# A change to a kernel

A Trainium2 kernel in raw Bass. Each change is traced through the code before it is run; then its result is given, and at the end why.

## The inputs

From the reference program:

~~~python
kernel_name = 'mk_vit_tower_cls_d1_tok_img768_r4_f1ec3d'
~~~

The reference program's inputs, by name, type and shape:

~~~text
x: float32 [64, 3, 96, 96]
cls_tok: float32 [1, 1, 192]
L0_tok_W: float32 [192, 768]
L0_tok_b: float32 [192]
L0_attn_qkv_w: float32 [576, 192]
L0_attn_qkv_b: float32 [576]
L0_attn_ln_g: float32 [192]
L0_attn_ln_b: float32 [192]
L0_ffn_f_know: float32 [128, 192, 128]
L0_ffn_r_know: float32 [128, 128, 192]
L0_ffn_W_fk: float32 [192, 64]
L0_ffn_b_fk: float32 [64]
L0_ffn_W_rk: float32 [192, 64]
L0_ffn_b_rk: float32 [64]
L0_ffn_emb_fk: float32 [128, 64]
L0_ffn_emb_rk: float32 [128, 64]
~~~

## The kernel

This version passes the check below. Parts that the changes do not touch are left out, as marked.

~~~python
import numpy as np
import concourse.bass as bass
from concourse import mybir
from contextlib import ExitStack
F32 = mybir.dt.float32
BF16 = mybir.dt.bfloat16
I32 = mybir.dt.int32
U32 = mybir.dt.uint32
ALU = mybir.AluOpType
ACT = mybir.ActivationFunctionType
AX = mybir.AxisListType
BATCH, CH, IMG, PATCH = 64, 3, 96, 16
HP = IMG // PATCH
TOK = HP * HP + 1
D = 192
DH = D // 2
HEADS, HD = 12, 16
HEADS_PER_QUAD = 4
QUADS = HEADS // HEADS_PER_QUAD
# ... lines 20 to 23 left out
G_IMG = 8
GROUPS = BATCH // G_IMG
RING_USES = 6
TILES = G_IMG // 2
SPAN = 64 + TOK
PAD = TOK + 2
SUB = G_IMG // 2 * CH * HP
LINE = PATCH * IMG
VG = 3
VGROUPS = HEADS // VG
VW = HD + 1
EXPERTS, RANK, DS, TOPK = 128, 128, 64, 4
TOKENS = BATCH * TOK
ROWS = 128
# ... lines 38 to 41 left out
EARLY = (GROUPS - 1) * G_IMG * TOK // ROWS
# ... lines 43 to 49 left out
def tower(nc, x, cls_tok, tok_w, tok_b, qkv_w, qkv_b, ln_g, ln_b,
          f_know, r_know, w_fk, b_fk, w_rk, b_rk, emb_fk, emb_rk, out):
    ctx = ExitStack()
    with ctx:
# ... lines 54 to 58 left out
        bank = [ctx.enter_context(nc.psum_tensor(f"bank{i}", [128, 512], F32)) for i in range(8)]
        h2_dram = nc.dram_tensor("h2_dram", [PTOK, D], F32, kind="Internal").ap()
        wide_dram = nc.dram_tensor("wide_dram", [SLOTS, D], F32, kind="Internal").ap()
        mid_dram = nc.dram_tensor("mid_dram", [SLOTS, RANK], F32, kind="Internal").ap()
        ident = sb("ident", [128, 128])
        ones = sb("ones", [128, 128])
        before = sb("before", [128, 128], BF16)
        after = sb("after", [128, 128], BF16)
# ... lines 67 to 79 left out
        qk_scale = sb("qk_scale", [128, 2])
# ... lines 81 to 85 left out
        w_qkT = sb("w_qkT", [DH, 2, 2 * D])
# ... lines 87 to 91 left out
        qk_bias = sb("qk_bias", [128, 2 * QUADS])
# ... lines 93 to 140 left out
        xnT = sb("xnT", [DH, 2, G_IMG, TOK])
        xnT_rep = sb("xnT_rep", [DH, 2 * G_IMG, VG, TOK])
        qk_pad = sb("qk_pad", [128, 2 * QUADS * G_IMG, PAD])
        qk_sum = sb("qk_sum", [128, 2 * QUADS * G_IMG, TOK])
# ... lines 145 to 200 left out
        ring_filled = sem("ring_filled")
        ring_emptied = sem("ring_emptied")
        queries_filled = sem("queries_filled")
        queries_padded = sem("queries_padded")
        keys_padded = sem("keys_padded")
# ... lines 206 to 220 left out
        h_ready = sem("h_ready")
        res_ready = sem("res_ready")
        res_used = sem("res_used")
        xn_ready = sem("xn_ready")
        xn_transposed = sem("xn_transposed")
        xnT_copied = sem("xnT_copied")
        sums_ready = sem("sums_ready")
        cat_ready = sem("cat_ready")
        quad_ready = sem("quad_ready")
        v_filled = sem("v_filled")
        v_masked = sem("v_masked")
# ... lines 232 to 235 left out
        pT_copied = sem("pT_copied")
# ... lines 237 to 280 left out
        def _(sp):
            sp.sem_inc(stored, 1)
            for i in range(2):
                sp.sem_inc(comb_out[1][i], 1)
            sp.dma_start(lines[0][:], lines_view[0:SUB, :]).then_inc(lines_loaded[0], 16)
            sp.dma_start(lines[1][:], lines_view[SUB:2 * SUB, :]).then_inc(lines_loaded[1], 16)
            n = 0
            sp.dma_start(tok_nat[:], tok_w.rearrange("(c p) k -> p c k", p=DH)).then_inc(tok_loaded, 16)
            for dst, src in (
# ... lines 290 to 300 left out
                sp.dma_start(dst, src, allow_slow_non_contiguous=True).then_inc(w_loaded, 16)
                n += 1
            sp.wait_ge(w_loaded, 16 * n)
            for a in range(2):
                sp.dma_start(tok_bias[64 * a:64 * a + 1, :], cls_tok[0]).then_inc(cls_loaded, 16)
            sp.wait_ge(consts, 1)
            sp.dma_start(h2_dram[TOKENS:PTOK, :], zeros[0:PTOK - TOKENS, 0:D]).then_inc(zeroed, 16)
            def zero_slots(g):
                for dram, width in ((wide_dram, D), (mid_dram, RANK)):
                    k = SLOTS * width // 128 // ZW // GROUPS
                    view = dram.rearrange("(p r) d -> p (r d)", p=128).rearrange("p (k z) -> p k z", z=ZW)
                    sp.dma_start(view[:, bass.ds(g * k, k), :], zeros[:, None, :].to_broadcast([128, k, ZW]))\
                      .then_inc(zeroed, 16)
            def store_group(g):
                sp.wait_ge(h2_ready, TILES * (g + 1))
                for a in range(2):
                    rows = h2_dram[bass.ds(g * G_IMG * TOK, G_IMG * TOK), :]
                    view = rows.rearrange("(t a n) d -> n t a d", a=2, n=TOK)
                    sp.dma_start(view[:, :, a, :], h2[64 * a:64 * a + TOK]).then_inc(stored, 16)
            def load_lines(g1):
                for s in range(2):
                    sp.wait_ge(patches_ready, 2 * (g1 - 1) + s + 1)
# ... lines 323 to 334 stand in the diff
            zero_slots(GROUPS - 1)
            store_group(GROUPS - 1)
            sp.wait_ge(h2r_loaded, 16)
            sp.wait_ge(stored, 32 * GROUPS + 1)
            sp.wait_ge(zeroed, 16 * (1 + 2 * GROUPS))
            sp.dma_start(h2r[:, EARLY:, :], h2_tiles[:, EARLY:, :]).then_inc(h2r_loaded, 16)
            def expert_loads(layer, filled):
                src = (wide_dram, mid_dram)[layer]
                width = (D, RANK)[layer]
                used = sp.value_load(steps_used[0:1, layer:layer + 1], min_val=1, max_val=STEPS)
# ... lines 345 to 350 left out
                def load_rows(s, r):
                    rows = src[bass.ds((s * RING + r) * (SB * ROWS), SB * ROWS), :]
                    sp.dma_start(xs[r][:, :, 0:width], rows.rearrange("(k p) d -> p k d", p=ROWS))\
                      .then_inc(xs_loaded[layer][r], 16)
                def load_weights(experts, r):
                    for k in range(SB):
                        e = experts[r * SB + k]
                        if layer == 0:
                            sp.dma_start(fw[r][0:DH, k, :], f_view[bass.ds(e * DH, DH), :])\
                              .then_inc(fw_loaded[0][r], 16)
                        else:
                            sp.dma_start(fw[r][:, k, 0:D], r_view[bass.ds(e * RANK, RANK), :])\
# ... lines 363 to 366 left out
                for i in range(2):
                    sp.wait_ge(filled[i], 64 * (PAIRS + (1 - i)))
                for r in range(RING):
                    load_rows(0, r)
                with sp.Fori(0, STEPS - 1) as s, sp.If(s + 1 < used):
                    experts = owners(s + 1)
                    for r in range(RING):
                        sp.wait_ge(y_filled[layer], 2 * (s * RING + r) + 2 + 2 * RING)
                        load_rows(s + 1, r)
                        load_weights(experts, r)
            sp.wait_ge(plan_ev, 4)
            expert_loads(0, scattered)
            sp.wait_ge(comb_ready[0], 1)
            expert_loads(1, comb_out[0])
            def store_out(t, i, n):
                sp.wait_ge(comb_ready[1], t + 1)
                sp.dma_start(out[bass.ds(t * ROWS, n), :], comb[i][0:n, :]).then_inc(comb_out[1][i], 16)
            with sp.Fori(0, PAIRS) as p:
# ... lines 385 to 387 left out
            for i in range(2):
                sp.wait_ge(comb_out[1][i], 16 * (PAIRS + (1 - i)) + 1)
        @block.gpsimd
        def _(pool):
            step = [0]
            def link(ins):
                step[0] += 1
                ins.then_inc(pool_step, 1)
# ... lines 396 to 425 left out
            def regroup(g1, s):
                pool.wait_ge(lines_loaded[s], 16 * (g1 + 1))
                take(pool)
                if not (isinstance(g1, int) and g1 == 0):
                    pool.wait_ge(ring_filled, RING_USES * (g1 - 1) + 2 * s + 2)
                    take(pool)
                for half in range(HALVES):
                    w = LINE // HALVES
                    src = lines[s][:, half * w:(half + 1) * w].rearrange("q (r w c) -> q w r c", r=8, c=PATCH)
# ... lines 435 to 470 stand in the diff
                take(pool)
                for e in range(TOPK):
                    pool.indirect_dma_start(wide_dram, bass.IndirectOffsetOnAxis(ap=slot_now[i][:, e:e + 1], axis=0),
                                            x2t[i][:], None).then_inc(scattered[i], 16)
            with pool.Fori(0, PAIRS) as p:
                for i in range(2):
                    scatter_x2(2 * p + i, i)
            scatter_x2(PAIRED, 0)
            def expert_rows(layer):
                width = (RANK, D)[layer]
                used = pool.value_load(steps_used[0:1, layer:layer + 1], min_val=1, max_val=STEPS)
                with pool.Fori(0, STEPS) as s, pool.If(s < used):
# ... lines 483 to 507 left out
            with pool.Fori(0, PAIRS) as p:
# ... lines 509 to 515 left out
            with pool.Fori(0, PAIRS) as p:
# ... lines 517 to 522 left out
        def _(pe):
# ... lines 524 to 530 left out
            def filled(ins):
                fills[0] += 1
                ins.then_inc(setup_ps, 1)
# ... lines 534 to 557 left out
            def projection_biases():
                b = room()
                pe.wait_ge(setup_ev, 13)
                for n in range(QUADS):
                    cols = slice(n * 128, (n + 1) * 128)
                    for j in range(2):
                        pe.matmul(b[:, n:n + 1], w_qkT[:, j, cols], b_col[:, j:j + 1], start=j == 0, stop=False)
                    last = pe.matmul(b[:, n:n + 1], qk_brow[0:1, cols], ones[0:1, 0:1], start=False, stop=True)
# ... lines 566 to 571 left out
            def router():
# ... lines 573 to 577 left out
                pe.wait_ge(ring_emptied, 2 + 4)
# ... lines 579 to 590 left out
            def to_pixels(g1, u0, s):
                pe.wait_ge(patches_ready, 2 * g1 + s + 1)
                for half in range(HALVES):
                    u = 2 * s + half
                    pe.wait_ge(ring_emptied, u0 + u + 1)
                    cols = bank[u % 2][:, 0:HP * SUB].rearrange("p (k b c y v) -> p k v b c y", k=CH, b=4, c=CH, y=HP)
                    for w in range(HP):
                        last = pe.transpose(cols[:, w % CH, w // CH], patches[s][:, half, w, :], ident[0:SUB, 0:SUB])
                    last.then_inc(ring_filled, 1)
            def embed(g1, j, first):
                f, t = divmod(j, 2)
# ... lines 602 to 608 stand in the diff
                                     pixT[:, half, c, 2 * j:2 * j + 2, :].rearrange("p a n -> p (a n)"),
# ... lines 610 to 641 stand in the diff
                                         w_vT[:, j, :], start=j == 0, stop=j == 1)
                    if t == 1:
                        last.then_inc(v_filled, 1)
            def scores(g, j):
                if j == 0:
                    pe.wait_ge(quad_ready, g + 1)
                    pe.wait_ge(cat_ready, 2 * g + 4)
                pe.wait_ge(scores_read, TILES * g + j + 1)
                b = bank[4 + 2 * (j % 2)]
                for a in range(2):
                    for i in range(QUADS):
                        w = HEADS_PER_QUAD * TOK
                        last = pe.matmul(b[64 * a:64 * a + TOK, i * w:(i + 1) * w], qk[:, i, 2 * j + a, :],
                                         k_quad[:, i * G_IMG + 2 * j + a].rearrange("p a b -> p (a b)"),
                                         start=True, stop=True)
                last.then_inc(scores_done, 1)
            def turn(g, j):
                pe.wait_ge(probs_ready, TILES * g + j + 1)
                pe.wait_ge(pT_copied, TILES * g + j + 1)
# ... lines 661 to 665 left out
            def attend(g, j):
                pe.wait_ge(pT_copied, TILES * g + j + 2)
                pe.wait_ge(o_read, TILES * g + j + 1)
                if j == 0:
                    pe.wait_ge(v_masked, 4 * (g + 1))
                for a in range(2):
                    for v in range(VGROUPS):
                        last = pe.matmul(bank[3][64 * a:64 * a + TOK, 256 + v * VG * VW:256 + (v + 1) * VG * VW],
                                         probsT[:, j % 2, v, 64 * a:64 * a + TOK],
                                         vals[:, 2 * j + a, v].rearrange("p a b -> p (a b)"),
# ... lines 676 to 702 stand in the diff
            pe.wait_ge(w_loaded, 16 * 12)
            projection_weights()
            for s in range(2):
                to_pixels(0, 0, s)
            projection_biases()
            for j in range(TILES):
                embed(0, j, True)
# ... lines 710 to 718 stand in the diff
            pe.matmul(bank[4][:, 0:256], zeros_bf[:, 0:128], zeros_bf[:], start=True, stop=False,
                      skip_group_check=True)
            def route_transpose(t, i):
                pe.wait_ge(x2t_ready, t + 1)
                pe.wait_ge(x2T_copied, t + 1)
                for j in range(2):
                    last = pe.transpose(bank[i][0:DH, j * ROWS:(j + 1) * ROWS], x2t[i][:, j * DH:(j + 1) * DH],
# ... lines 726 to 752 left out
            with pe.Fori(0, PAIRS - 1) as p:
# ... lines 754 to 772 left out
            def experts(layer):
# ... lines 774 to 778 left out
                def transposed(s, n):
# ... lines 780 to 783 left out
                    for j in range(parts):
                        src = xs[r][:, k, j:D:2] if layer == 0 else xs[r][:, k, 0:RANK]
                        last = pe.transpose(bank[n % 2][0:kp, j * ROWS:(j + 1) * ROWS], src, ident[:])
                    last.then_inc(filled_, 1)
                transposed(0, 0)
                with pe.Fori(0, STEPS) as s, pe.If(s < used):
                    for n in range(BODY):
# ... lines 791 to 801 left out
                        dst = bank[2 + (n // 2) % 2][:, (k % 2) * 256:(k % 2) * 256 + width]
                        for j in range(parts):
                            w = fw[r][0:kp, k, j * 128:(j + 1) * 128] if layer == 0 else fw[r][:, k, 0:D]
                            last = pe.matmul(dst, xsT[n % 2][0:kp, j * ROWS:(j + 1) * ROWS], w,
# ... lines 806 to 811 left out
        def _(act):
            act.sem_inc(ring_emptied, 2)
            act.sem_inc(pT_copied, 1)
# ... lines 815 to 819 left out
            for a, n, w in ((pixT[:].rearrange("p a b c d -> p (a b c) d"), HALVES * CH * G_IMG, 64),
                            (qk_pad[:], 2 * QUADS * G_IMG, PAD)):
                act.activation(a, zeros[:, None, 0:w].to_broadcast([128, n, w]), ACT.Copy)\
                   .then_inc(cleared, 1)
            act.wait_ge(cleared, 2)
            def pixels(g1, u0):
                for u in range(4):
                    s, half = divmod(u, 2)
                    act.wait_ge(ring_filled, u0 + u + 1)
                    if u == 0 and not (isinstance(g1, int) and g1 == 0):
                        act.wait_ge(patch_done, 2 * g1)
# ... lines 831 to 861 stand in the diff
                    last = act.activation(k_quad[:, :, hh, :], qk[:, QUADS:].rearrange("p i m n -> p (i m) n"),
                                          ACT.Copy, scale=head_rows[:, hh:hh + 1])
                last.then_inc(quad_ready, 1)
            def exps(g, j):
                act.wait_ge(scores_read, TILES * g + j + 3)
                p = probs[:, j % 2].rearrange("p a b -> p (a b)")
                act.activation(p, p, ACT.Exp).then_inc(probs_ready, 1)
            def copy_pT(g, j):
                act.wait_ge(p_transposed, TILES * g + j + 3)
# ... lines 871 to 893 stand in the diff
                   .then_inc(x2T_copied, 1)
            def route_exp(t, i):
                act.wait_ge(nmax_ready, t + 1)
                for r in range(2):
                    act.activation(escr[i][:, r, :], logit[i][:, r, :], ACT.Exp, bias=nmax[i][:, r:r + 1],
                                   accum_out=zsum[i][:, r:r + 1])
                    last = act.activation(etop[i][:, r, :], top8[i][:, r, 0:TOPK], ACT.Exp,
                                          bias=nmax[i][:, r:r + 1])
# ... lines 902 to 906 left out
            def route_x2(t, i):
                act.wait_ge(x2T_filled, t + 1)
                act.activation(x2t[i][:], h2r[:, bass.ds(t, 1), :].rearrange("p t d -> p (t d)"), ACT.Identity,
                               bias=nb2[:, bass.ds(t, 1)], scale=rs2[:, bass.ds(t, 1)]).then_inc(x2t_ready, 1)
# ... lines 911 to 924 left out
            with act.Fori(0, PAIRS - 2) as p:
# ... lines 926 to 932 left out
            def experts(layer):
                cols = (256, 128)[layer]
                kp = (DH, RANK)[layer]
                used = act.value_load(steps_used[0:1, layer:layer + 1], min_val=1, max_val=STEPS)
                with act.Fori(0, STEPS) as s, act.If(s < used):
                    for n in range(BODY):
                        act.wait_ge(t_filled[layer], s * BODY + n + 1)
                        act.activation(xsT[n % 2][0:kp, 0:cols], bank[n % 2][0:kp, 0:cols], ACT.Copy)\
# ... lines 941 to 945 left out
        def _(dve):
            step = [0]
            def link(ins):
                step[0] += 1
                ins.then_inc(dve_step, 1)
                dve.wait_ge(dve_step, step[0])
            dve.sem_inc(cat_ready, 2)
# ... lines 953 to 958 left out
            def root_guess(y, a, steps):
                dve.tensor_scalar(y.bitcast(I32), a.bitcast(I32), -0.5, float(0x5f3759df), ALU.mult, ALU.add)\
                   .then_inc(steps, 1)
            def root_newton(y, a, t, steps, n, i):
# ... lines 963 to 967 left out
                dve.scalar_tensor_tensor(y, t, 1.5, y, ALU.add, ALU.mult).then_inc(steps, 1)
# ... lines 969 to 982 left out
            link(dve.scalar_tensor_tensor(qk_scale[:, 0:1], neigh[:], -SCALE * BETA, tmp_col[:], ALU.mult, ALU.add))
            link(dve.memset(qk_scale[:, 1:2], 1.0))
# ... lines 985 to 993 left out
            for c in range(6):
                b = got()
                for j in range(2):
                    dst = w_qkT[:, j, c * DH:(c + 1) * DH] if c < 4 else w_vT[:, j, (c - 4) * DH:(c - 3) * DH]
                    last = dve.tensor_copy(dst, b[0:DH, j * DH:(j + 1) * DH])
# ... lines 999 to 1003 left out
            link(dve.tensor_reduce(emb_n2[:], emb_sq[:], axis=AX.X, op=ALU.add))
# ... lines 1005 to 1007 left out
            link(dve.tensor_scalar(emb_n1[:], emb_n1[:], 1e-8, None, ALU.add))
# ... lines 1009 to 1012 left out
            for c in range(2):
                for parity in range(2):
                    last = dve.tensor_copy(qk_bias[64 * c:64 * c + 64, parity:2 * QUADS:2],
                                           b[64 * parity:64 * parity + 64, 0:QUADS])
            link(last)
            for q in range(2):
                n = slice(q * QUADS, (q + 1) * QUADS)
                last = dve.tensor_scalar(qk_bias[:, n], qk_bias[:, n], qk_scale[:, q:q + 1], None, ALU.mult)
# ... lines 1021 to 1023 left out
            for j in range(2):
                dve.tensor_scalar(w_qkT[:, j, :], w_qkT[:, j, :], g_col[:, j:j + 1], None, ALU.mult)
                dve.tensor_scalar(w_vT[:, j, :], w_vT[:, j, :], g_col[:, j:j + 1], None, ALU.mult)
            dve.wait_ge(consts, 3)
            for m in range(G_IMG):
# ... lines 1029 to 1036 left out
            def embedded(g1, f):
                dve.wait_ge(patch_done, 2 * g1 + f + 1)
                if f == 0 and not (isinstance(g1, int) and g1 == 0):
                    dve.wait_ge(res_ready, g1)
                dve.tensor_tensor(h[:, 2 * f:2 * f + 2, :],
                                  bank[2 + 3 * f][0:SPAN, 0:2 * D].rearrange("p (t d) -> p t d", t=2),
                                  tok_bias[:, None, :].to_broadcast([SPAN, 2, D]), ALU.add).then_inc(h_ready, 1)
                dve.wait_ge(h_ready, 2 * g1 + f + 1)
                take(dve)
                for j in range(2 * f, 2 * f + 2):
                    last = dve.bn_stats(st[:, j, :], h[:, j, :])
                if f == 1:
                    last.then_inc(st_ready, 1)
            def variance(g1):
                dve.wait_ge(st_ready, 3 * g1 + 1)
                take(dve)
                for j in range(TILES):
                    last = dve.bn_aggr(mv[:, j, :], st[:, j, :])
                last.then_inc(st_ready, 1)
                dve.wait_ge(st_ready, 3 * g1 + 2)
                dve.tensor_scalar(va[:], mv[:, :, 1], 1 + LN_EPS, LN_EPS * LN_EPS, ALU.mult, ALU.add).then_inc(st_ready, 1)
                dve.wait_ge(st_ready, 3 * (g1 + 1))
                root_guess(rr[:], va[:], rr_step)
            def newton(g1, i):
                root_newton(rr[:], va[:], rt[:], rr_step, ROOT * g1, i)
            def normalise(g1):
                dve.wait_ge(rr_step, ROOT * (g1 + 1))
                for j in range(TILES):
                    if j == 0 and not (isinstance(g1, int) and g1 == 0):
                        dve.wait_ge(xn_transposed, 2 * g1)
                    dve.tensor_scalar(xn[:, j, :], h[:, j, :], mv[:, j, 0:1], rr[:, j:j + 1],
                                      ALU.subtract, ALU.mult).then_inc(xn_ready, 1)
            def values(g, f):
                mask = head_mask[:, None, :, 0:HD].to_broadcast([VG * TOK, 2 * VGROUPS, VG, HD])
                dve.wait_ge(v_filled, 4 * g + f + 1)
                src = bank[2 + 3 * (f % 2)][0:VG * TOK, 0:2 * D]
                dve.tensor_tensor(vals[:, 2 * f:2 * f + 2].rearrange("p m a b c -> p (m a) b c")[:, :, :, 0:HD],
                                  src.rearrange("p (a b c) -> p a b c", b=VG, c=HD), mask, ALU.mult)\
                   .then_inc(v_masked, 1)
            def cat(g, k):
                n = QUADS * G_IMG
                q = 1 - k
                dve.wait_ge(sums_ready, 2 * g + k + 1)
                dve.scalar_tensor_tensor(
                    qk[:, q * QUADS:(q + 1) * QUADS].rearrange("p a b c -> p (a b) c"),
                    qk_sum[:, q * n:(q + 1) * n, :], neigh[:, 0:1], qk_pad[:, q * n:(q + 1) * n, 1:1 + TOK],
                    ALU.mult, ALU.add).then_inc(cat_ready, 1)
            def softmax_in(g, j):
                b = bank[4 + 2 * (j % 2)]
                dve.wait_ge(scores_done, TILES * g + j + 1)
                s = b[0:SPAN, 0:HEADS * TOK].rearrange("p (a b) -> p a b", b=TOK)
                dve.tensor_reduce(smax[:, j % 2, :], s, axis=AX.X, op=ALU.max).then_inc(smax_ready, 1)
                dve.wait_ge(smax_ready, TILES * g + j + 1)
                dve.wait_ge(p_transposed, TILES * g + j + 1)
                dve.tensor_tensor(probs[:, j % 2], s, smax[:, j % 2, :, None].to_broadcast([SPAN, HEADS, TOK]),
                                  ALU.subtract).then_inc(scores_read, 1)
            def finish(g, j):
                dve.wait_ge(pv_done, TILES * g + j + 1)
                o = bank[3][0:SPAN, 256:256 + HEADS * VW].rearrange("p (a b) -> p a b", b=VW)
                dve.reciprocal(rsum[:], o[:, :, HD]).then_inc(fin_step, 1)
                dve.wait_ge(fin_step, TILES * g + j + 1)
                dve.tensor_tensor(att[:], o[:, :, 0:HD], rsum[:, :, None].to_broadcast([SPAN, HEADS, HD]),
                                  ALU.mult).then_inc(o_read, 1)
                dve.wait_ge(o_read, TILES * g + j + 2)
# ... lines 1101 to 1103 left out
                dve.tensor_tensor(h2[:, j, :], att[:].rearrange("p a b -> p (a b)"), h_res[:, j, :], ALU.add)\
                   .then_inc(h2_ready, 1)
                if j == TILES - 1:
                    dve.wait_ge(h2_ready, TILES * (g + 1))
                    dve.sem_inc(res_used, 1)
            def queries(g):
                dve.wait_ge(queries_filled, g + 1)
                for m in range(2):
                    src = bank[7][64 * m:64 * m + 64, 0:G_IMG * TOK].rearrange("p (i n) -> p i n", n=TOK)
                    for c in range(2):
                        half = slice(64 * c, 64 * c + 64)
# ... lines 1115 to 1155 stand in the diff
            def token_factors(lo, hi, part):
                dve.wait_ge(st2_ready, hi)
                for t in range(lo, hi):
                    last = dve.bn_aggr(mv2[:, t, :], st2[:, t, :])
                last.then_inc(va2_step, 1)
                dve.wait_ge(va2_step, 2 * part + 1)
                dve.tensor_scalar(va2[:, lo:hi], mv2[:, lo:hi, 1], LN_EPS, None, ALU.add).then_inc(va2_step, 1)
# ... lines 1163 to 1166 left out
            embedded(0, 0)
            embedded(0, 1)
            b = got()
            dve.tensor_copy(embT[:].rearrange("p r d -> p (r d)"), b[0:DS, 0:256]).then_inc(setup_ev, 1)
            variance(0)
            for i in range(3):
                newton(0, i)
            normalise(0)
            b = got()
# ... lines 1176 to 1184 stand in the diff
                                         rs2[:, bass.ds(t, 1)], ALU.subtract, ALU.mult)
            def route_top(t, i, weigh):
                dve.wait_ge(logit_filled, t + 1)
                dve.wait_ge(exp_done, t + 1)
                dve.tensor_tensor(logit[i][:].rearrange("p r n -> p (r n)"), bank[2 + i][:, 0:256], r_bias[:],
                                  ALU.add).then_inc(logit_ready, 1)
                if weigh:
# ... lines 1192 to 1218 left out
            def weight_sum(t, i):
                dve.wait_ge(exp_done, t + 3)
                dve.tensor_reduce(s4[i][:], etop[i][:], axis=AX.X, op=ALU.add).then_inc(wt_step, 1)
            def weight_den(t, i):
                dve.wait_ge(wt_step, 4 * t + 1)
                dve.scalar_tensor_tensor(den[i][:], zsum[i][:], 1e-8, s4[i][:], ALU.mult, ALU.add).then_inc(wt_step, 1)
# ... lines 1225 to 1234 left out
            token_stats(EARLY, TTILES)
            token_factors(EARLY, TTILES, 1)
            with dve.Fori(0, PAIRS - 1) as p:
# ... lines 1238 to 1246 left out
            link(dve.tensor_reduce(cum[:], diag[:], axis=AX.X, op=ALU.add))
            link(dve.tensor_scalar(cnt_i[:], cum[:], float(ROWS - 1), None, ALU.add))
# ... lines 1249 to 1268 left out
            link(dve.tensor_reduce(steps_f[:], step_has[:], axis=AX.X, op=ALU.add))
            dve.tensor_copy(steps_used[:], steps_f[:]).then_inc(plan_ev, 1)
            def slot(t, i, k):
                dve.tensor_tensor(srank[i][:], rank[:, bass.ds(t, 1), :].rearrange("p a b -> p (a b)"), base_b[:],
                                  ALU.add).then_inc(slot_step, 1)
# ... lines 1274 to 1284 left out
                if not (isinstance(k, int) and k == 0):
# ... lines 1286 to 1290 left out
            with dve.Fori(0, PAIRS - 1) as p:
# ... lines 1292 to 1294 left out
            def combine(layer, t, i, k):
# ... lines 1296 to 1298 left out
                for e in range(TOPK):
                    we = w[:, layer * TOPK + e:layer * TOPK + e + 1]
                    g = gat[i][:, e, 0:width]
                    if e == 0 and layer == 0:
                        ins = dve.tensor_scalar(acc[i][:, 0, 0:width], g, we, None, ALU.mult)
                    else:
                        prev = h2r[:, bass.ds(t, 1), :].rearrange("p t d -> p (t d)") if e == 0 else acc[i][:, (e - 1) % 2, 0:width]
                        dst = comb[i][:, 0:width] if e == TOPK - 1 else acc[i][:, e % 2, 0:width]
                        if e == TOPK - 1:
                            if layer == 1:
                                dve.wait_ge(comb_out[1][i], 16 * (k - 1) + 1)
                            elif not (isinstance(k, int) and k == 1):
# ... lines 1311 to 1313 left out
                        ins = dve.scalar_tensor_tensor(dst, g, we, prev, ALU.mult, ALU.add)
                    if e < TOPK - 1:
                        ins.then_inc(comb_step[layer], 1)
                        dve.wait_ge(comb_step[layer], (TOPK - 1) * t + e + 1)
                    else:
                        ins.then_inc(comb_ready[layer], 1)
# ... lines 1320 to 1322 left out
            def tiles(layer):
# ... lines 1324 to 1328 left out
                with dve.Fori(0, PAIRS - 2) as p:
# ... lines 1330 to 1336 left out
            def experts(layer):
                width = (RANK, D)[layer]
                used = dve.value_load(steps_used[0:1, layer:layer + 1], min_val=1, max_val=STEPS)
                def step(s):
                    for q in range(BODY // 2):
                        r = q // 2
                        dve.wait_ge(y_filled[layer], s * (BODY // 2) + q + 1 + 2 * RING)
                        if q % 2 == 0 and not isinstance(s, int):
                            dve.wait_ge(y_stored[layer][r], 16 * s)
                        src = bank[2 + q % 2][:].rearrange("p (k w) -> p k w", k=2)[:, :, 0:width]
                        dve.tensor_copy(os_[r][:, 2 * (q % 2):2 * (q % 2) + 2, 0:width], src)\
                           .then_inc(y_copied[layer], 1)
                step(0)
                with dve.Fori(0, STEPS - 1) as s, dve.If(s + 1 < used):
# ... lines 1351 to 1371 left out
~~~

## The check

Each version is built for the chip and then run in the instruction-level simulator with its race detector on. The run must end, and the outputs must be finite and agree with the reference within bounds. A version can fail by a data race, a semaphore race, a deadlock, NaN or inf, wrong values, a read of memory that it has not written, or a refusal by the build. The simulator fills memory that was never written with NaN and refuses most reads of bytes that still belong to an earlier tile.

## Change 1, to the kernel above

~~~diff
--- before.py
+++ after.py
@@ -323,12 +323,14 @@
                     row = g1 * (2 * SUB) + s * SUB
                     sp.dma_start(lines[s][:], lines_view[bass.ds(row, SUB), :]).then_inc(lines_loaded[s], 16)
             load_lines(1)
-            with sp.Fori(0, GROUPS - 2) as g:
-                load_lines(g + 2)
+            load_lines(2)
+            with sp.Fori(0, GROUPS - 3) as g:
+                load_lines(g + 3)
                 zero_slots(g)
                 store_group(g)
-            zero_slots(GROUPS - 2)
-            store_group(GROUPS - 2)
+            for g in (GROUPS - 3, GROUPS - 2):
+                zero_slots(g)
+                store_group(g)
             h2_tiles = h2_dram.rearrange("(t p) d -> p t d", p=ROWS)
             sp.wait_ge(stored, 32 * (GROUPS - 1) + 1)
             sp.dma_start(h2r[:, 0:EARLY, :], h2_tiles[:, 0:EARLY, :]).then_inc(h2r_loaded, 16)
@@ -435,36 +437,46 @@
                     dst = patches[s][:, half].rearrange("q w (r c) -> q w r c", c=PATCH)
                     last = pool.tensor_copy(dst, src)
                 last.then_inc(patches_ready, 1)
-            def group(g, more):
+            def sums(g, k):
+                n = QUADS * G_IMG
+                q = 1 - k
+                if k == 0:
+                    pool.wait_ge(keys_padded, g + 1)
+                else:
+                    pool.wait_ge(ring_emptied, 2 + 4 + RING_USES * g + 2)
+                    pool.wait_ge(queries_padded, g + 1)
+                pool.wait_ge(cat_ready, 2 * g + k + 1)
+                v = qk_pad[:, q * n:(q + 1) * n, :]
+                pool.tensor_tensor(qk_sum[:, q * n:(q + 1) * n, :], v[:, :, 0:TOK], v[:, :, 2:PAD],
+                                   ALU.add).then_inc(sums_ready, 1)
+            def residual(g):
                 pool.wait_ge(h_ready, 2 * (g + 1))
                 pool.wait_ge(res_used, g + 1)
                 pool.tensor_tensor(h_res[:], h[:], v_bias[:, None, :].to_broadcast([SPAN, TILES, D]),
                                    ALU.add).then_inc(res_ready, 1)
-                n = QUADS * G_IMG
-                for k in range(2):
-                    q = 1 - k
-                    if k == 0:
-                        pool.wait_ge(keys_padded, g + 1)
-                    else:
-                        pool.wait_ge(ring_emptied, 2 + 4 + RING_USES * g + 2)
-                        pool.wait_ge(queries_padded, g + 1)
-                    pool.wait_ge(cat_ready, 2 * g + k + 1)
-                    v = qk_pad[:, q * n:(q + 1) * n, :]
-                    pool.tensor_tensor(qk_sum[:, q * n:(q + 1) * n, :], v[:, :, 0:TOK], v[:, :, 2:PAD],
-                                       ALU.add).then_inc(sums_ready, 1)
-                if more > 1:
+            def group(g, more):
+                if more > 0:
+                    sums(g + 1, 0)
+                    sums(g + 1, 1)
+                    residual(g + 1)
+                if more > 2:
                     for s in range(2):
-                        regroup(g + 2, s)
+                        regroup(g + 3, s)
             for s in range(2):
                 regroup(0, s)
             head_masks()
             for s in range(2):
                 regroup(1, s)
             routing_constants()
-            with pool.Fori(0, GROUPS - 2) as g:
-                group(g, 2)
+            residual(0)
+            sums(0, 0)
+            sums(0, 1)
+            for s in range(2):
+                regroup(2, s)
+            with pool.Fori(0, GROUPS - 3) as g:
+                group(g, 3)
+            group(GROUPS - 3, 2)
             group(GROUPS - 2, 1)
-            group(GROUPS - 1, 0)
             pool.wait_ge(zeroed, 16 * (1 + 2 * GROUPS))
             def scatter_x2(t, i):
                 pool.wait_ge(slot_ready, t + 1)
@@ -602,7 +614,7 @@
                 if j == 0:
                     pe.wait_ge(ring_emptied, RING_USES * g1 + 4 + 2)
                 if t == 0 and not first:
-                    pe.wait_ge(v_masked, 4 * g1 - 1 + f)
+                    pe.wait_ge(xnT_copied, 2 * (g1 - 1) + f + 1)
                 for kt in range(CH * HALVES):
                     c, half = divmod(kt, HALVES)
                     last = pe.matmul(bank[2 + 3 * f][:, t * D:(t + 1) * D],
@@ -610,32 +622,38 @@
                                      tok_wT[:, kt, :], start=kt == 0, stop=kt == CH * HALVES - 1)
                 if t == 1:
                     last.then_inc(patch_done, 1)
-            def project(g):
+            def turn_xn(g):
                 for j in range(TILES):
                     f, t = divmod(j, 2)
                     pe.wait_ge(xn_ready, TILES * g + j + 1)
+                    if t == 0 and not (isinstance(g, int) and g == 0):
+                        pe.wait_ge(v_masked, 4 * g - 1 + f)
                     for k in range(2):
                         last = pe.transpose(bank[2 + 3 * f][0:DH, k * 256 + t * 128:k * 256 + t * 128 + SPAN],
                                             xn[:, j, k * DH:(k + 1) * DH], ident[0:SPAN, 0:SPAN])
                     if t == 1:
                         last.then_inc(xn_transposed, 1)
-                pe.wait_ge(xnT_copied, 2 * (g + 1))
-                for n in range(QUADS):
-                    cols = slice((QUADS - 1 - n) * 128, (QUADS - n) * 128)
-                    if n < 2:
-                        pe.wait_ge(ring_emptied, 4 + RING_USES * g + n + 1)
-                    else:
-                        pe.wait_ge(pT_copied, TILES * g + 1)
-                    dst = (bank[0], bank[1], bank[7])[n]
-                    for j in range(2):
-                        last = pe.matmul(dst[:, 0:G_IMG * TOK], w_qkT[:, j, cols],
-                                         xnT[:, j].rearrange("p i n -> p (i n)"), start=j == 0, stop=j == 1)
-                    last.then_inc(ring_filled if n < 2 else queries_filled, 1)
+            def project(g, n):
+                cols = slice((QUADS - 1 - n) * 128, (QUADS - n) * 128)
+                if n == 0:
+                    pe.wait_ge(xnT_copied, 2 * (g + 1))
+                if n < 2:
+                    pe.wait_ge(ring_emptied, 4 + RING_USES * g + n + 1)
+                else:
+                    pe.wait_ge(pT_copied, TILES * g + 1)
+                dst = (bank[0], bank[1], bank[7])[n]
+                for j in range(2):
+                    last = pe.matmul(dst[:, 0:G_IMG * TOK], w_qkT[:, j, cols],
+                                     xnT[:, j].rearrange("p i n -> p (i n)"), start=j == 0, stop=j == 1)
+                last.then_inc(ring_filled if n < 2 else queries_filled, 1)
+            def project_values(g, embedding):
                 pe.wait_ge(rep_ready, g + 1)
                 for m in range(G_IMG):
                     f, t = divmod(m, 2)
                     if t == 0 and f >= 2:
                         pe.wait_ge(v_masked, 4 * g + f - 1)
+                    elif t == 0 and embedding:
+                        pe.wait_ge(h_ready, 2 * (g + 1) + f + 1)
                     for j in range(2):
                         last = pe.matmul(bank[2 + 3 * (f % 2)][0:VG * TOK, t * D:(t + 1) * D],
                                          xnT_rep[:, j * G_IMG + m].rearrange("p r n -> p (r n)"),
@@ -676,27 +694,35 @@
                                          start=True, stop=True)
                 last.then_inc(pv_done, 1)
             def attention(g, more):
-                project(g)
-                if more:
-                    to_pixels(g + 1, 4 + RING_USES * g + 2, 0)
+                ring = 4 + RING_USES * (g + 1) + 2
                 scores(g, 0)
                 scores(g, 1)
-                if more:
-                    to_pixels(g + 1, 4 + RING_USES * g + 2, 1)
-                    for j in range(TILES - 1):
-                        embed(g + 1, j, False)
+                if more > 0:
+                    turn_xn(g + 1)
                 turn(g, 0)
+                if more > 0:
+                    project(g + 1, 0)
                 scores(g, 2)
-                if more:
-                    embed(g + 1, TILES - 1, False)
+                if more > 0:
+                    project(g + 1, 1)
                 turn(g, 1)
                 scores(g, 3)
                 attend(g, 0)
                 turn(g, 2)
                 attend(g, 1)
                 turn(g, 3)
+                if more > 1:
+                    to_pixels(g + 2, ring, 0)
                 attend(g, 2)
+                if more > 0:
+                    project(g + 1, 2)
                 attend(g, 3)
+                if more > 1:
+                    to_pixels(g + 2, ring, 1)
+                    for j in range(TILES):
+                        embed(g + 2, j, False)
+                if more > 0:
+                    project_values(g + 1, more > 1)
             pe.wait_ge(consts, 2)
             pe.wait_ge(tok_loaded, 16)
             token_weights()
@@ -710,9 +736,18 @@
             router()
             pe.wait_ge(weights_ready, 1)
             pe.wait_ge(setup_ev, 18)
-            with pe.Fori(0, GROUPS - 1) as g:
-                attention(g, True)
-            attention(GROUPS - 1, False)
+            turn_xn(0)
+            for n in range(QUADS):
+                project(0, n)
+            for s in range(2):
+                to_pixels(1, 4 + 2, s)
+            for j in range(TILES):
+                embed(1, j, False)
+            project_values(0, True)
+            with pe.Fori(0, GROUPS - 2) as g:
+                attention(g, 2)
+            attention(GROUPS - 2, 1)
+            attention(GROUPS - 1, 0)
             pe.wait_ge(consts, 4)
             pe.wait_ge(o_read, TILES * GROUPS + 1)
             pe.wait_ge(scores_read, TILES * GROUPS + 2)
@@ -831,31 +866,33 @@
                     src = bank[u % 2][:, 0:HP * SUB].rearrange("p (k b n) -> p k b n", k=CH, b=4)
                     dst = pixT[:, half, :, s * 4:(s + 1) * 4, 1:TOK]
                     act.activation(dst, src, ACT.Copy).then_inc(ring_emptied, 1)
-            def projections(g):
+            def copy_xnT(g):
                 for f in range(2):
                     act.wait_ge(xn_transposed, 2 * g + f + 1)
                     src = bank[2 + 3 * f][0:DH, :].rearrange("p (k a n) -> p k a n", k=2, a=4)[:, :, :, 0:TOK]
                     act.activation(xnT[:, :, 4 * f:4 * f + 4, :], src, ACT.Copy).then_inc(xnT_copied, 1)
+            def replicate(g):
                 act.wait_ge(xnT_copied, 2 * (g + 1))
                 act.activation(xnT_rep[:], xnT[:].rearrange("p k (i o) n -> p (k i) o n", o=1)
                                .to_broadcast([DH, 2 * G_IMG, VG, TOK]), ACT.Copy).then_inc(rep_ready, 1)
-                for n, m in ((0, 5), (0, 4), (1, 3), (1, 2)):
-                    q = m // QUADS
-                    if m == 5:
-                        act.wait_ge(cat_ready, 2 * g + 1)
-                    if m == 2:
-                        act.wait_ge(cat_ready, 2 * g + 2)
-                    if m % 2 == 1:
-                        act.wait_ge(ring_filled, 4 + RING_USES * g + n + 1)
-                    src = bank[n][64 * (m % 2):64 * (m % 2) + 64, 0:G_IMG * TOK].rearrange("p (i n) -> p i n", n=TOK)
-                    for c in range(2):
-                        half = slice(64 * c, 64 * c + 64)
-                        ins = act.activation(qk_pad[half, m * G_IMG:(m + 1) * G_IMG, 1:1 + TOK], src, ACT.Identity,
-                                             bias=qk_bias[half, m:m + 1], scale=qk_scale[half, q:q + 1])
-                    if m == 3:
-                        ins.then_inc(keys_padded, 1)
-                    elif m % 2 == 0:
-                        ins.then_inc(ring_emptied, 1)
+            def pad(g, m):
+                n = (5 - m) // 2
+                q = m // QUADS
+                if m == 5:
+                    act.wait_ge(cat_ready, 2 * g + 1)
+                if m == 2:
+                    act.wait_ge(cat_ready, 2 * g + 2)
+                if m % 2 == 1:
+                    act.wait_ge(ring_filled, 4 + RING_USES * g + n + 1)
+                src = bank[n][64 * (m % 2):64 * (m % 2) + 64, 0:G_IMG * TOK].rearrange("p (i n) -> p i n", n=TOK)
+                for c in range(2):
+                    half = slice(64 * c, 64 * c + 64)
+                    ins = act.activation(qk_pad[half, m * G_IMG:(m + 1) * G_IMG, 1:1 + TOK], src, ACT.Identity,
+                                         bias=qk_bias[half, m:m + 1], scale=qk_scale[half, q:q + 1])
+                if m == 3:
+                    ins.then_inc(keys_padded, 1)
+                elif m % 2 == 0:
+                    ins.then_inc(ring_emptied, 1)
             def quads(g):
                 act.wait_ge(cat_ready, 2 * g + 3)
                 for hh in range(HEADS_PER_QUAD):
@@ -871,23 +908,40 @@
                 act.activation(probsT[:, j % 2].rearrange("p a b -> p (a b)"), bank[7][0:VG * TOK, 0:VGROUPS * SPAN],
                                ACT.Copy).then_inc(pT_copied, 1)
             def attention(g, more):
-                projections(g)
-                quads(g)
-                if more:
-                    pixels(g + 1, 4 + RING_USES * g + 2)
                 exps(g, 0)
+                if more > 0:
+                    copy_xnT(g + 1)
                 exps(g, 1)
                 copy_pT(g, 0)
+                if more > 0:
+                    pad(g + 1, 5)
+                    pad(g + 1, 4)
                 exps(g, 2)
                 copy_pT(g, 1)
+                if more > 0:
+                    pad(g + 1, 3)
                 exps(g, 3)
+                if more > 0:
+                    pad(g + 1, 2)
                 copy_pT(g, 2)
                 copy_pT(g, 3)
+                if more > 1:
+                    pixels(g + 2, 4 + RING_USES * (g + 1) + 2)
+                if more > 0:
+                    replicate(g + 1)
+                    quads(g + 1)
             pixels(0, 0)
             act.wait_ge(weights_ready, 1)
-            with act.Fori(0, GROUPS - 1) as g:
-                attention(g, True)
-            attention(GROUPS - 1, False)
+            copy_xnT(0)
+            for m in (5, 4, 3, 2):
+                pad(0, m)
+            pixels(1, 4 + 2)
+            replicate(0)
+            quads(0)
+            with act.Fori(0, GROUPS - 2) as g:
+                attention(g, 2)
+            attention(GROUPS - 2, 1)
+            attention(GROUPS - 1, 0)
             def route_T(t, i):
                 act.wait_ge(x2T_filled, t + 3)
                 act.activation(x2T[i][:].rearrange("p j n -> p (j n)"), bank[i][0:DH, 0:2 * ROWS], ACT.Copy)\
@@ -1115,41 +1169,41 @@
                         last = dve.tensor_scalar(qk_pad[half, m * G_IMG:(m + 1) * G_IMG, 1:1 + TOK], src,
                                                  qk_scale[half, 0:1], qk_bias[half, m:m + 1], ALU.mult, ALU.add)
                 last.then_inc(queries_padded, 1)
+            def prepare(g, embedding):
+                if embedding:
+                    embedded(g + 1, 0)
+                    embedded(g + 1, 1)
+                    variance(g + 1)
+                for f in range(3):
+                    values(g, f)
+                    if embedding:
+                        newton(g + 1, f)
+                if embedding:
+                    normalise(g + 1)
+                values(g, 3)
             def attention(g, more):
-                queries(g)
-                values(g, 0)
-                cat(g, 0)
-                values(g, 1)
-                cat(g, 1)
-                if not more:
+                softmax_in(g, 0)
+                softmax_in(g, 1)
+                softmax_in(g, 2)
+                if more == 0:
                     dve.wait_ge(h2r_loaded, 16)
                     token_stats(0, EARLY // 2)
-                values(g, 2)
-                values(g, 3)
-                softmax_in(g, 0)
-                softmax_in(g, 1)
-                if not more:
-                    token_stats(EARLY // 2, EARLY)
-                if more:
-                    embedded(g + 1, 0)
-                softmax_in(g, 2)
-                if more:
-                    embedded(g + 1, 1)
                 softmax_in(g, 3)
                 finish(g, 0)
-                if more:
-                    variance(g + 1)
-                    newton(g + 1, 0)
+                if more == 0:
+                    token_stats(EARLY // 2, EARLY)
                 finish(g, 1)
-                if more:
-                    newton(g + 1, 1)
+                if more > 0:
+                    cat(g + 1, 0)
                 finish(g, 2)
-                if more:
-                    newton(g + 1, 2)
-                    normalise(g + 1)
+                if more > 0:
+                    queries(g + 1)
                 else:
                     token_factors(0, EARLY, 0)
                 finish(g, 3)
+                if more > 0:
+                    cat(g + 1, 1)
+                    prepare(g + 1, more > 1)
             def token_stats(lo, hi):
                 for t in range(lo, hi):
                     dve.bn_stats(st2[:, t, :], h2r[:, t, :]).then_inc(st2_ready, 1)
@@ -1176,9 +1230,14 @@
             dve.tensor_copy(r_mat[:].rearrange("p j n -> p (j n)"), b[0:DH, 0:512]).then_inc(setup_ev, 1)
             b = got()
             dve.tensor_copy(r_bias[:], b[:, 0:256]).then_inc(setup_ev, 1)
-            with dve.Fori(0, GROUPS - 1) as g:
-                attention(g, True)
-            attention(GROUPS - 1, False)
+            queries(0)
+            cat(0, 0)
+            cat(0, 1)
+            prepare(0, True)
+            with dve.Fori(0, GROUPS - 2) as g:
+                attention(g, 2)
+            attention(GROUPS - 2, 1)
+            attention(GROUPS - 1, 0)
             def normalised(t, i):
                 return dve.tensor_scalar(x2t[i][:], h2r[:, bass.ds(t, 1), :].rearrange("p t d -> p (t d)"),
                                          mv2[:, bass.ds(t, 1), 0:1].rearrange("p t o -> p (t o)"),
~~~

### Trace

**Step 1. Hunks in order.**
- SP: `load_lines(2)` is hoisted. The loop has GROUPS-3 = 5 trips with `load_lines(g + 3)`, and groups 5 and 6 are zeroed and stored after it. Touches `lines`, `lines_loaded`, `zeroed`, `stored`.
- Pool: `group` is split into `sums` and `residual`, run for g+1, with `regroup(g + 3)`. Touches `qk_sum`, `h_res`, `patches`.
- PE `embed`: the bank 2/5 guard becomes `xnT_copied`.
- PE `project` is split into `turn_xn` (banks 2/5), `project` (0/1/7) and `project_values` (2/5, new `h_ready` wait).
- PE `attention` and prologue: pipelined one group ahead.
- ACT: `copy_xnT`, `replicate` and `pad` are separated, with reordered `attention` and a prologue.
- DVE: `prepare`, reordered `attention`, and a prologue.

**Step 2. SP and pool coverage.** Lines for 0, 1 and 2 are loaded ahead, and the loop g=0..4 loads 3..7. Zeroing covers 0..4, then 5 and 6, then 7, which meets `16 * (1 + 2 * GROUPS)`. Pool regroups 0, 1, 2, then 3..7. Sums and residuals cover 0, then 1..5 in the loop, then 6 and 7. `load_lines(3)` waits `patches_ready` 5 and 6, from `regroup(2, s)`. That waits `lines_loaded` 48, from the hoisted `load_lines(2)`, and `ring_filled` 8 and 10, from `to_pixels(1)`. No circle exists here.

**Step 3. Ring of banks 0/1.** `ring_emptied` starts at 2.
- Fills 0..3 are group 0 pixels, 4 and 5 are `project(0)`, 6..9 are `to_pixels(1, 6)`, and 10 and 11 are `project(1)`.
- In trip 0, `project(1,0)` waits 11 = 2+9, meaning fill 8 (bank 0, u=2) was emptied. `project(1,1)` waits 12.
- `to_pixels(2, 12, 0)` waits 13 and 14, the emptying by `pad(1,4)` and `pad(1,2)`.
- `to_pixels(2, 12, 1)` waits 15 and 16, the first two `pixels(2)` copies, and `embed(2,0)` waits 18.

In `pad`, n is 0,0,1,1 for m=5,4,3,2. ACT empties in the same order as PE fills. The last use is `project(7)`, with no pixels after it. Counts hold.

**Step 4. Banks 2/5.** The order is now `turn_xn(g+1)`, `embed(g+2)`, `project_values(g+1)`.
- `turn_xn(1)` waits `v_masked` 3 for bank 2 and 4 for bank 5. These are `values(0,2)` and `values(0,3)`, the last readers.
- `embed(2)` waits `xnT_copied` 3 and 4, from `copy_xnT(1)`, so ACT has finished reading.
- `project_values(1, True)` waits `h_ready` 5 and 6. `embedded(2,f)` produces 2*2+f+1, so these match. For f=2 and 3 it waits `v_masked` 5 and 6.
- `project_values(7, False)` has no h wait, but no embedding preceded it. Its `rep_ready` 8 follows `xnT_copied` 16, so both banks have been read.

Could two engines meet in one of these banks? Each bank change is covered by a completion count from its reader.

**Step 5. Bank 7.** `project(1,2)` waits `pT_copied` 5 = initial 1 plus four copies, the last being `copy_pT(0,3)`. `turn(0,3)` is already issued. Does `turn(1,0)` overwrite unread queries? `scores(1,0)` waits `cat_ready` 6, which needs `cat(1,1)`. That stands after `queries(1)`, and its `sums(1,1)` waits `queries_padded` 2. PE cannot reach the turn earlier.

**Step 6. SBUF buffers reused a group early.**
- `xnT`: `copy_xnT(1)` needs `xn_transposed`, issued by PE after `project(0,2)` and after `rep_ready` 1 was waited on.
- `xnT_rep`: ACT reaches `replicate(1)` only past `p_transposed` counts from PE, and those transposes follow `project_values(0)`.
- `qk_pad` keys: `pad(1,5)` waits `cat_ready` 3, `cat(0,0)`. Queries: `pad(1,2)` waits 4, `cat(0,1)`.
- `qk_sum`: `sums(1,k)` waits 3+k, its previous cat.
- `k_quad`: `quads(1)` waits `cat_ready` 5. `cat(1,0)` comes after `softmax_in(0,3)`, which waited `scores_done` 4, so `scores(0,3)` has finished reading. The same line protects `qk`.
- `vals`: `values(1,*)` come after `finish(0,3)`, which waits `pv_done` 4.
- `xn`: `normalise(2)` waits `xn_transposed` 4. `pixT`: `pixels(2)` waits `patch_done` 4, both halves of `embed(1)`.

**Step 7. h and h_res.** `residual(1)` waits `h_ready` 4 and `res_used` 2. The latter is raised after `finish(0,3)`, so `h_res` is free. `embedded(2,0)` waits `res_ready` 2, so h is not overwritten early. Does `finish` wait for its residual? For groups 0..6, `prepare(g, True)` runs `embedded(g + 1, 0)`, which waits `res_ready` g+1 before `finish(g,0)`. For group 7, `prepare(7, False)` has no such wait, and `residual(7)` now follows `sums(7,1)`, so the former cover through sums is gone. The order then rests on whatever stands in lines 1101 to 1103, directly before the `h_res` read. Those lines are left out. The printed lines show neither a missing wait nor its presence.

**Step 8. Circular waits, trip g=0.**
- PE: scores 0 and 1, then `turn_xn(1)` (`xn_ready` from the prologue's `prepare(0)`).
- `turn(0,0)` needs `exps(0,0)`. `project(1,0)` needs `copy_xnT(1)`, the next ACT item. `turn(0,1)` needs `copy_pT(0,0)`, also ahead of `pad(1,5)` on ACT.
- ACT `pad(1,3)` needs `project(1,1)`, which PE issues before `turn(0,1)`.
- DVE `cat(1,0)` needs `sums(1,0)`, fed by that pad. It stands before `finish(0,2)`, and `attend(0,2)` does not need `finish(0,2)` (`o_read` 3 is `finish(0,1)`).
- DVE `queries(1)` needs `project(1,2)`, after `attend(0,2)` and before `attend(0,3)`. `copy_pT(0,3)` needs only `turn(0,3)`.
- `attend(0,3)` needs `o_read` 4, `finish(0,2)`, ahead of `queries(1)`.
- `cat(1,1)` needs `sums(1,1)`. `residual(1)` needs `finish(0,3)`, earlier on DVE. `embedded(2)` follows, then `project_values(1, True)`, then `values`.

The next SP iteration needs `regroup(3, s)`, whose `ring_filled` 14 and 16 come from `to_pixels(2)` in trip 0. No cycle appears.

**Step 9. Prologue and tail.** `pad(0,*)` use the initial `cat_ready` 2, `residual(0)` needs `res_used` 1, and `embed(1)` needs `ring_emptied` 12 = 2+4+2+4. The cats produce the 3 and 4 that `quads(0)` and `scores(0,0)` need. For group 7, `token_stats` waits `h2r_loaded` 16, and SP issues that load after `store_group(6)`, which needs only `finish(6,3)`. `attention(6, 1)` runs `prepare(7, False)`, matched by `project_values(7, False)`. PE, ACT and DVE trip counts are all 6, 1, 1.

**Step 10. Operands.** Pool's moved compute still touches only SBUF (`qk_pad`, `qk_sum`, `h`, `v_bias`, `h_res`, `lines`, `patches`). DMA never names PSUM, and no instruction has a new shape. Each changed semaphore keeps its single incrementing engine, in order.

**Step 11. Forecast.** Every printed reuse closes by a count. The riskiest new access is `embed(g + 2)` and then `project_values` sharing banks 2/5, closed by `pe.wait_ge(h_ready, 2 * (g + 1) + f + 1)` and the `xnT_copied` wait. The remaining doubt is group 7's `h_res` read behind unseen lines, which would be a race if unguarded. The printed lines point to a pass.

Verdict before the run: it passes the check (chance of passing: 82 in 100).

### Result

The version passed the check.

## Why change 1 passed

A near version failed with a data race:

~~~text
PsumBankConflict: PSUM bank conflict (core 0): PE WRITE(bank5) and the earlier DVE READ(bank5) both use PSUM bank 5, partitions 0-31, and nothing orders them: the earlier instruction is DVE instruction #132 and engine PE is only synchronized with DVE instructions through #130.
Prior Instruction I-3174 : DVE TensorTensor wait:S[v_filled]>=4 out=[dt.float32@vals_set+1224:[[1632, 111], [17, 24], [1, 16]]] in=[dt.float32@bank5_set:[[512, 111], [1, 384]], dt.float32@head_mask_set:[[51, 111], [0, 8], [17, 3], [1, 16]]] op=AluOpType.mult  update:S[v_masked]++1
[cut]
~~~

From that version to this one:

~~~diff
--- before.py
+++ after.py
@@ -627,4 +627,6 @@
                     f, t = divmod(j, 2)
                     pe.wait_ge(xn_ready, TILES * g + j + 1)
+                    if t == 0 and not (isinstance(g, int) and g == 0):
+                        pe.wait_ge(v_masked, 4 * g - 1 + f)
                     for k in range(2):
                         last = pe.transpose(bank[2 + 3 * f][0:DH, k * 256 + t * 128:k * 256 + t * 128 + SPAN],
~~~

Banks 2 and 5 now pass from `values(g, f)` on DVE to `turn_xn(g + 1)` on PE, one group early. The line that keeps this right is `pe.wait_ge(v_masked, 4 * g - 1 + f)`. With g = 1 it asks for 3 before bank 2 and 4 before bank 5, meaning the completed reads of `values(0, 2)` and `values(0, 3)`.

The near version lacks exactly that wait, and its only guard there was `xn_ready`. In `prepare`, `normalise(g + 1)` stands after `values(g, 2)` but before `values(g, 3)`. The first bank 5 transpose has j = 2 and waits `xn_ready` 7, the third of four `normalise` instructions. Counting back from #132, that is #130, the one the message gives as PE's limit. The blamed read waits `v_filled` 4 and writes at `vals_set+1224`, which is 6 × 204, so it is `values(0, 3)`. Bank 2 was already covered by the order on DVE.

The deciding rule is the message's: a PE write and a DVE read of one bank and the same partitions need an order. The Trainium skill's PSUM page agrees, by bank × quadrant, and says the chip raises `PSUM_COLLISION`. The near version on a chip: not run.

The trace in hindsight. Step 4 decided it: `v_masked` 3 for bank 2 and 4 for bank 5, "the last readers", recount correctly. Step 4 did not separate the two halves: only the bank 5 wait closes a gap, because `xn_ready` already orders the bank 2 case. Step 11 named `embed` and `project_values` as the riskiest sharing. The near run instead points at `turn_xn` after `values`, which step 4 had closed. Step 7 left group 7's `h_res` read resting on left-out lines. The pass settles that doubt for the simulator only, since those lines are not printed.

To carry over. When a producer into a shared PSUM bank is moved a group ahead, count its waits against the last reader of each bank. Of the incrementing engine's own readers, a data-ready semaphore covers only those that stand before its increment.
